# A first hand-synchronised kernel for four residual graph layers, with explicit semaphores on every engine, an eight-slot adjacency ring and eight shared PSUM banks

A Trainium2 kernel in raw Bass, reviewed for correctness before it was run.

## The reference

~~~python
import numpy as np
import jax
import jax.numpy as jnp
def _softmax(x, axis=-1):
    return jax.nn.softmax(x, axis=axis)
def _gelu(x):
    return jax.nn.gelu(x, approximate=True)
def _silu(x):
    return jax.nn.silu(x)
def _sigmoid(x):
    return jax.nn.sigmoid(x)
def _layernorm(x, axis=-1, eps=1e-05):
    m = jnp.mean(x, axis=axis, keepdims=True)
    v = jnp.var(x, axis=axis, keepdims=True)
    return (x - m) / jnp.sqrt(v + eps)
def _scatter_add(tgt, idx, src, axis=0):
    return tgt.at[idx].add(src)
def _segment_sum(src, seg, n):
    return jax.ops.segment_sum(src, seg, n)
kernel_name = 'mk_adj_resnorm_d4_adj_r2_f84c0d'
def setup_inputs(seed: int=0):
    np.random.seed(seed)
    _w = jnp.asarray
    def _rec_inputs():
        import jax
        import jax.numpy as jnp
        _gk = jax.random.key(seed)
        x = -0.0005207 + 1.001 * jax.random.normal(jax.random.fold_in(_gk, 1), (4096, 128), jnp.float32)
        _a = jax.random.bernoulli(jax.random.fold_in(_gk, 2), 0.00390625, (4096, 4096))
        _a = jnp.logical_or(_a, jnp.eye(4096, dtype=bool))
        _af = _a.astype(jnp.float32)
        _af = _af * jax.random.uniform(jax.random.fold_in(_gk, 3), (4096, 4096), jnp.float32, 0.05, 0.00012207)
        adj = _af
        return (x, adj)
    x, adj = _rec_inputs()
    def _L0_gnn_setup():
        import jax, jax.numpy as jnp
        import numpy as np
        N_NODES = 4096
        D_FEAT = 128
        key = jax.random.key(seed)
        k1, k2, k3, k4, k5 = jax.random.split(key, 5)
        X = jax.random.normal(k1, (N_NODES, D_FEAT), dtype=jnp.float32)
        A_hat = jax.random.uniform(k2, (N_NODES, N_NODES), dtype=jnp.float32) / N_NODES
        w_global = jax.random.uniform(k3, (1,), dtype=jnp.float32)
        w_local = jax.random.uniform(k4, (N_NODES,), dtype=jnp.float32)
        W_agg = jax.random.normal(k5, (D_FEAT, D_FEAT), dtype=jnp.float32) / np.sqrt(D_FEAT)
        return {'X': X, 'A_hat': A_hat, 'w_global': w_global, 'w_local': w_local, 'W_agg': W_agg}
    _L0_gnn_all = _L0_gnn_setup()
    _L0_gnn_in = {k: v for k, v in _L0_gnn_all.items() if k in ('w_global', 'w_local', 'W_agg')}
    del _L0_gnn_all
    def _L1_gnn_setup():
        import jax, jax.numpy as jnp
        import numpy as np
        N = 4096
        D = 128
        DENSITY = 0.02
        key = jax.random.key(seed)
        k1, k2, k3, k4 = jax.random.split(key, 4)
        inputs = jax.random.normal(k1, (N, D), dtype=jnp.float32)
        vals = jax.random.uniform(k2, (N, N), dtype=jnp.float32, minval=0.1, maxval=1.0)
        mask = jax.random.uniform(k3, (N, N), dtype=jnp.float32) < DENSITY
        adj = jnp.where(mask, vals, 0.0)
        H_v = 0.1 * jax.random.normal(k4, (D, 1), dtype=jnp.float32)
        return {'inputs': inputs, 'adj': adj, 'H_v': H_v}
    _L1_gnn_all = _L1_gnn_setup()
    _L1_gnn_in = {k: v for k, v in _L1_gnn_all.items() if k in ('H_v',)}
    del _L1_gnn_all
    def _L2_gnn_setup():
        import jax, jax.numpy as jnp
        import numpy as np
        N = 10000
        D = 128
        F = 128
        K = F // 8
        key = jax.random.key(seed)
        k1, k2, k3, k4, k5 = jax.random.split(key, 5)
        h = jax.random.normal(k1, (N, D), dtype=jnp.float32)
        adj = jax.random.uniform(k2, (N, N), dtype=jnp.float32)
        W1 = jax.random.normal(k3, (D, K), dtype=jnp.float32) * 0.05
        W2 = jax.random.normal(k4, (K, D, F), dtype=jnp.float32) * 0.05
        b = jax.random.normal(k5, (K, F), dtype=jnp.float32) * 0.05
        return {'h': h, 'adj': adj, 'W1': W1, 'W2': W2, 'b': b}
    _L2_gnn_all = _L2_gnn_setup()
    _L2_gnn_in = {k: v for k, v in _L2_gnn_all.items() if k in ('W1', 'W2', 'b')}
    del _L2_gnn_all
    def _L3_gnn_setup():
        import jax, jax.numpy as jnp
        import numpy as np
        N_NODES = 8192
        D_FEAT = 128
        key = jax.random.key(seed)
        k1, k2, k3 = jax.random.split(key, 3)
        x = jax.random.normal(k1, (N_NODES, D_FEAT), dtype=jnp.float32)
        adj_matrix = jax.random.uniform(k2, (N_NODES, N_NODES), dtype=jnp.float32) / N_NODES
        W = jax.random.normal(k3, (D_FEAT, D_FEAT), dtype=jnp.float32) / np.sqrt(D_FEAT)
        b = jnp.zeros((D_FEAT,), dtype=jnp.float32)
        return {'x': x, 'adj_matrix': adj_matrix, 'W': W, 'b': b}
    _L3_gnn_all = _L3_gnn_setup()
    _L3_gnn_in = {k: v for k, v in _L3_gnn_all.items() if k in ('W', 'b')}
    del _L3_gnn_all
    return {'x': x, 'adj': adj, 'L0_gnn_w_global': _L0_gnn_in['w_global'], 'L0_gnn_w_local': _L0_gnn_in['w_local'], 'L0_gnn_W_agg': _L0_gnn_in['W_agg'], 'L1_gnn_H_v': _L1_gnn_in['H_v'], 'L2_gnn_W1': _L2_gnn_in['W1'], 'L2_gnn_W2': _L2_gnn_in['W2'], 'L2_gnn_b': _L2_gnn_in['b'], 'L3_gnn_W': _L3_gnn_in['W'], 'L3_gnn_b': _L3_gnn_in['b']}
def reference(x, adj, L0_gnn_w_global, L0_gnn_w_local, L0_gnn_W_agg, L1_gnn_H_v, L2_gnn_W1, L2_gnn_W2, L2_gnn_b, L3_gnn_W, L3_gnn_b):
    import jax
    import jax.numpy as jnp
    def _L0_gnn_ref(X, A_hat, w_global, w_local, W_agg):
        import jax, jax.numpy as jnp
        import numpy as np
        N_NODES = 4096
        D_FEAT = 128
        agg = jax.nn.relu(A_hat @ X @ W_agg)
        s = (jax.nn.sigmoid(w_global) * jax.nn.sigmoid(w_local))[:, None]
        return s * agg + X - s * X
    def _L1_gnn_ref(inputs, adj, H_v):
        import jax, jax.numpy as jnp
        import numpy as np
        N = 4096
        D = 128
        DENSITY = 0.02
        scores = jnp.squeeze(inputs @ H_v, -1)
        mask = adj != 0.0
        logits = adj * scores[None, :]
        neg = jnp.asarray(jnp.finfo(logits.dtype).min, logits.dtype)
        logits = jnp.where(mask, logits, neg)
        m = jnp.max(logits, axis=1, keepdims=True)
        e = jnp.where(mask, jnp.exp(logits - m), 0.0)
        s = jnp.sum(e, axis=1, keepdims=True)
        weights = e / jnp.where(s > 0, s, 1.0)
        return weights @ inputs
    def _L2_gnn_ref(h, adj, W1, W2, b):
        import jax, jax.numpy as jnp
        import numpy as np
        N = 10000
        D = 128
        F = 128
        K = F // 8
        node = h @ W1
        hw = jnp.einsum('nc,kcf->nkf', h, W2)
        x = jnp.einsum('nk,nkf->nf', node, hw)
        x = adj @ x
        x = x + node @ b
        return jax.nn.relu(x)
    def _L3_gnn_ref(x, adj_matrix, W, b):
        import jax, jax.numpy as jnp
        import numpy as np
        N_NODES = 8192
        D_FEAT = 128
        h = jnp.einsum('nd,ed->ne', x, W) + b
        return jnp.matmul(adj_matrix, h)
    x = _layernorm(x + _L0_gnn_ref(x, adj, L0_gnn_w_global, L0_gnn_w_local, L0_gnn_W_agg), axis=-1)
    x = _layernorm(x + _L1_gnn_ref(x, adj, L1_gnn_H_v), axis=-1)
    x = _layernorm(x + _L2_gnn_ref(x, adj, L2_gnn_W1, L2_gnn_W2, L2_gnn_b), axis=-1)
    x = _layernorm(x + _L3_gnn_ref(x, adj, L3_gnn_W, L3_gnn_b), axis=-1)
    return x
_drawn_inputs = setup_inputs
def setup_inputs(seed=0):
    import zlib
    import numpy as np
    out = dict(_drawn_inputs(seed))
    spreads = {'L3_gnn_b': (0.0, 0.1)}
    factors = {'L0_gnn_w_local': 8.0, 'L1_gnn_H_v': 4.178}
    for name, (base, spread) in spreads.items():
        noise = np.random.default_rng([zlib.crc32(name.encode()), seed]).standard_normal(out[name].shape)
        drawn = base * np.exp(spread * noise) if base else spread * noise
        out[name] = jnp.asarray(drawn.astype(out[name].dtype))
    for name, factor in factors.items():
        out[name] = (out[name] * factor).astype(out[name].dtype)
    return out
~~~

## The kernel

A first version; none has passed the check yet.

The kernel runs all four layers in one launch, keeping node features in SBUF and streaming the 4096x4096 adjacency through an eight-slot ring. Layer 0 and half of layers 2 and 3 go group by group; the other half multiplies four row groups at once against wide slices. Layer 1 builds a masked softmax from row tiles scaled by 2^-80, transposes it on the tensor engine and weighs the features. The projections, bias terms and transposes of one group are interleaved with the products of the next, so that the tensor engine stays busy.

~~~python
from contextlib import ExitStack
import concourse.bass as bass
from concourse import mybir
F32 = mybir.dt.float32
BF16 = mybir.dt.bfloat16
ALU = mybir.AluOpType
ACT = mybir.ActivationFunctionType
P = 128
N = 4096
D = 128
TILES = N // P
GT = 4
GN = GT * P
GROUPS = N // GN
SLOT = 2048
RING = 8
CHUNKS = RING
K = 16
EPS = 1e-5
BIG = 2.0 ** 80
def build(nc, x, adj_rows, adj_cols, w_global, w_local, w_agg, h_v, w1, w2, b2, w3t, b3, out):
    with ExitStack() as ctx:
        def sb(name, shape, dt=F32):
            return ctx.enter_context(nc.sbuf_tensor(name, shape, dt))
        def sem(name):
            return ctx.enter_context(nc.semaphore(name))
        XA = sb("XA", [P, TILES * D])
        XB = sb("XB", [P, TILES * D])
        SG = sb("SG", [P, TILES * D])
        ring = sb("ring", [P, RING, SLOT])
        eT = sb("eT", [P, TILES, GN])
        prod = [eT[:, 4 * i:4 * i + 4, :].rearrange("p a (b f) -> p (a b) f", f=D) for i in range(2)]
        w2_sb = sb("w2_sb", [P, K * D])
        penalty = w2_sb[:, :].bitcast(BF16)
        acc_sb = sb("acc_sb", [P, 4, GN])
        y = sb("y", [P, GT, D])
        xn = sb("xn", [P, GT, D])
        xT_sb = sb("xT_sb", [P, GN])
        ident = sb("ident", [P, P])
        wagg_sb = sb("wagg_sb", [D, D])
        w3t_sb = sb("w3t_sb", [D, D])
        w1_sb = sb("w1_sb", [D, K])
        b2_sb = sb("b2_sb", [K, D])
        b3_sb = sb("b3_sb", [1, D])
        ones_row = sb("ones_row", [1, P])
        hv_sb = sb("hv_sb", [D, 1])
        hv_wide = sb("hv_wide", [D, P])
        gate = sb("gate", [P, TILES + 1])
        gate4 = sb("gate4", [P, GT])
        stats = sb("stats", [P, GT, 6])
        mv = sb("mv", [P, GT, 2])
        var4 = sb("var4", [P, GT])
        rstd = sb("rstd", [P, GT])
        minus_half = sb("minus_half", [P, GT])
        row_max = sb("row_max", [P, GT])
        neg_max = sb("neg_max", [P, GT])
        row_sum = sb("row_sum", [P, GT])
        has_edge = sb("has_edge", [P, GT])
        inv_sum = sb("inv_sum", [P, GT])
        node_all = sb("node_all", [P, TILES * K])
        node_cur = sb("node_cur", [P, 2, K])
        node4 = sb("node4", [P, GT * K])
        nodeT_sb = sb("nodeT_sb", [K, GN])
        acc = ctx.enter_context(nc.psum_tensor("acc", [P, 4, GN], F32))
        turn = ctx.enter_context(nc.psum_tensor("turn", [P, 2, GN], F32))
        nat = ctx.enter_context(nc.psum_tensor("nat", [P, GN], F32))
        xT = ctx.enter_context(nc.psum_tensor("xT", [P, GN], F32))
        nodeps = xT[:, 256:256 + K]
        landed = [sem(f"landed{i}") for i in range(RING)]
        x_landed = [sem(f"x_landed{i}") for i in range(4)]
        small_landed = sem("small_landed")
        w2_landed = sem("w2_landed")
        slot_free = sem("slot_free")
        stored = sem("stored")
        ident_zero = sem("ident_zero")
        consts = sem("consts")
        gate_exp = sem("gate_exp")
        gate_step = sem("gate_step")
        hv_ready = sem("hv_ready")
        acc_done = sem("acc_done")
        acc_saved = sem("acc_saved")
        nat_done = sem("nat_done")
        nat_read = sem("nat_read")
        y_part = sem("y_part")
        y_done = sem("y_done")
        stats_done = sem("stats_done")
        aggr_done = sem("aggr_done")
        var_done = sem("var_done")
        rstd_done = sem("rstd_done")
        x_done = sem("x_done")
        xT_done = sem("xT_done")
        xT_saved = sem("xT_saved")
        xn_kept = sem("xn_kept")
        small_done = sem("small_done")
        small_saved = sem("small_saved")
        pen_done = sem("pen_done")
        scaled = sem("scaled")
        max_done = sem("max_done")
        negmax_done = sem("negmax_done")
        exp_done = sem("exp_done")
        turned = sem("turned")
        evicted = sem("evicted")
        edge_done = sem("edge_done")
        recip_done = sem("recip_done")
        inv_done = sem("inv_done")
        p_xT = sem("p_xT")
        p_xT_saved = sem("p_xT_saved")
        p_node = sem("p_node")
        p_node_saved = sem("p_node_saved")
        p_hw = sem("p_hw")
        p_hw_read = sem("p_hw_read")
        mix_done = sem("mix_done")
        node4_done = sem("node4_done")
        nodeT_done = sem("nodeT_done")
        nodeT_saved = sem("nodeT_saved")
        def tile(buf, t):
            return buf[:, t * D:(t + 1) * D]
        def group(buf, g):
            return buf[:, bass.ds(g * GN, GN)]
        def pair(r):
            return ring[:, 2 * r:2 * r + 2, :].rearrange("p a n -> p (a n)")
        def products(it, slots):
            return it * RING + slots
        block = ctx.enter_context(nc.Block())
        @block.sync
        def _(sp):
            def load(it, c, src, before="product"):
                if before == "product":
                    sp.wait_ge(slot_free, products(it - 1, c + 1))
                elif before == "turns":
                    sp.wait_ge(turned, (it - GROUPS - 1) * (GT * CHUNKS) + 4 * (c + 1))
                sp.dma_start(ring[:, c, :].rearrange("p (a n) -> p a n", a=src.shape[1]), src).then_inc(landed[c], 16)
            def columns(g, c):
                return adj_cols[g, :, c * SLOT:(c + 1) * SLOT].rearrange("p (a n) -> p a n", a=1) if isinstance(g, int) \
                    else adj_cols[bass.ds(g, 1), :, c * SLOT:(c + 1) * SLOT].rearrange("o p n -> p o n")
            def wide(t):
                cols = slice(t * GN, (t + 1) * GN) if isinstance(t, int) else bass.ds(t * GN, GN)
                return adj_cols[0:4, :, cols].rearrange("g p n -> p g n")
            def rows(t, half):
                return adj_rows[bass.ds(t, 1), :, half * SLOT:(half + 1) * SLOT].rearrange("o p n -> p o n")
            for c in range(CHUNKS):
                load(0, c, columns(0, c), before="nothing")
            with sp.Fori(1, GROUPS) as g:
                for c in range(CHUNKS):
                    load(g, c, columns(g, c))
            for c in range(CHUNKS):
                load(GROUPS, c, rows(c // 2, c % 2))
            with sp.Fori(1, GROUPS) as g:
                for c in range(CHUNKS):
                    load(g + GROUPS, c, rows(g * GT + c // 2, c % 2), before="turns")
            sp.wait_ge(max_done, TILES)
            sp.dma_start(w2_sb[:, :], w2).then_inc(w2_landed, 16)
            for layer in (2, 3):
                for c in range(CHUNKS):
                    if layer == 2:
                        load(2 * GROUPS, c, wide(c), before="turns")
                    else:
                        load((layer - 1) * GROUPS, c, wide(c))
                with sp.Fori(1, 4) as m:
                    for c in range(CHUNKS):
                        load(m + (layer - 1) * GROUPS, c, wide(m * CHUNKS + c))
                with sp.Fori(4, GROUPS) as g:
                    for c in range(CHUNKS):
                        load(g + (layer - 1) * GROUPS, c, columns(g, c))
            with sp.Fori(0, GROUPS) as g:
                sp.wait_ge(x_done, g + (3 * GROUPS + 1))
                sp.dma_start(out[bass.ds(g, 1), :, :, :].rearrange("o t p d -> p (o t) d"),
                             group(XA, g).rearrange("p (t d) -> p t d", d=D)).then_inc(stored, 16)
            sp.wait_ge(stored, 16 * GROUPS)
        @block.gpsimd
        def _(pool):
            pool.memset(ident[:, :], 0.0).then_inc(ident_zero, 1)
            pool.memset(minus_half[:, :], -0.5).then_inc(consts, 1)
            pool.memset(ones_row[:, :], 1.0).then_inc(consts, 1)
            pool.wait_ge(ident_zero, 1)
            pool.affine_select(out=ident[:, :], in_=ident[:, :], compare_op=ALU.not_equal, fill=1.0, base=0,
                               pattern=[[-1, P]], channel_multiplier=1).then_inc(consts, 1)
            pool.wait_ge(consts, 3)
            with pool.Fori(0, 4 * GROUPS) as e:
                pool.wait_ge(var_done, e + 1)
                pool.tensor_tensor(rstd[:, :], var4[:, :], minus_half[:, :], ALU.pow).then_inc(rstd_done, 1)
        @block.scalar
        def _(act):
            for i in range(4):
                w = TILES * D // 4
                act.dma_start(XA[:, i * w:(i + 1) * w], x[:, i * w:(i + 1) * w]).then_inc(x_landed[i], 16)
            for dst, src in ((gate[:, 0:TILES], w_local), (gate[:, TILES:TILES + 1], w_global), (wagg_sb[:, :], w_agg),
                             (hv_sb[:, :], h_v), (w1_sb[:, :], w1), (b2_sb[:, :], b2), (w3t_sb[:, :], w3t),
                             (b3_sb[:, :], b3)):
                act.dma_start(dst, src).then_inc(small_landed, 16)
            act.wait_ge(small_landed, 16 * 8)
            act.activation(gate[:, :], gate[:, :], ACT.Exp, scale=-1.0).then_inc(gate_exp, 1)
            def save_acc(complete, value, bank, k=0, turned_back=None):
                act.wait_ge(complete, value)
                if turned_back is not None:
                    act.wait_ge(nat_done, turned_back)
                act.activation(acc_sb[:, k, :], bank, ACT.Copy).then_inc(acc_saved, 1)
            def save_xT(n):
                act.wait_ge(xT_done, n + 1)
                act.wait_ge(small_done, n)
                act.activation(xT_sb[:, :], xT[:, :], ACT.Copy).then_inc(xT_saved, 1)
            def keep_xn(e, n, dst):
                act.wait_ge(x_done, e + 1)
                act.activation(dst, xn[:, :, :].rearrange("p t d -> p (t d)"), ACT.Copy).then_inc(xn_kept, 1)
            def bank_of(b):
                return acc[:, bass.ds(b, 1), :].rearrange("p o n -> p (o n)")
            def layer0(g, first=False):
                save_acc(slot_free, products(g, RING), acc[:, 0, :] if first else bank_of(g % 4),
                         turned_back=None if first else g)
                keep_xn(g, g, group(XB, g))
                act.wait_ge(xT_done, g + 1)
                if not first:
                    act.wait_ge(small_done, g)
                act.activation(xT_sb[:, :], xT[:, :], ACT.Copy).then_inc(xT_saved, 1)
                act.wait_ge(small_done, g + 1)
                act.activation(group(SG, g), turn[:, 0, :], ACT.Copy, scale=1.0 / BIG).then_inc(small_saved, 1)
            layer0(0, first=True)
            with act.Fori(1, GROUPS) as g:
                layer0(g)
            def exponential(g, r, first=False):
                act.wait_ge(negmax_done, g * GT + (r + 1))
                if r == 0 and not first:
                    act.wait_ge(inv_done, g)
                act.activation(pair(r), pair(r), ACT.Exp, bias=neg_max[:, r:r + 1], scale=BIG,
                               accum_out=row_sum[:, r:r + 1]).then_inc(exp_done, 1)
            def evict(g, r):
                for c in range(CHUNKS):
                    act.wait_ge(turned, g * (GT * CHUNKS) + (r * CHUNKS + c + 1))
                    act.activation(eT[:, 4 * c:4 * c + 4, r * P:(r + 1) * P],
                                   turn[:, c % 2, :].rearrange("p (a n) -> p a n", a=4), ACT.Copy).then_inc(evicted, 1)
            def layer1(g, first=False, last=False):
                for r in range(GT):
                    if r < GT - 1:
                        exponential(g, r + 1)
                    elif not last:
                        exponential(g + 1, 0)
                    evict(g, r)
                    if r == 0 and not first:
                        save_acc(acc_done, g, bank_of((g + 3) % 4), turned_back=g + (GROUPS - 1))
            exponential(0, 0, first=True)
            layer1(0, first=True)
            with act.Fori(1, GROUPS - 1) as g:
                layer1(g)
            layer1(GROUPS - 1, last=True)
            save_acc(acc_done, GROUPS, acc[:, 3, :], turned_back=2 * GROUPS - 1)
            with act.Fori(0, TILES) as t:
                act.wait_ge(p_xT, t + 1)
                act.wait_ge(p_hw, t * 4)
                act.activation(xT_sb[:, 0:P], xT[:, 0:P], ACT.Copy).then_inc(p_xT_saved, 1)
            def layer2(g):
                act.wait_ge(nodeT_done, g)
                act.activation(node4[:, :], node_all[:, bass.ds(g * (GT * K), GT * K)], ACT.Copy).then_inc(node4_done, 1)
                save_acc(slot_free, products(GROUPS + 3, RING), bank_of(g), turned_back=g + 2 * GROUPS)
                act.wait_ge(nodeT_done, g + 1)
                act.wait_ge(nat_done, g + 2 * GROUPS)
                act.activation(nodeT_sb[:, :], xT[0:K, :], ACT.Copy).then_inc(nodeT_saved, 1)
            def layer2_rest(g):
                save_xT(g + GROUPS)
                act.wait_ge(small_done, g + (GROUPS + 1))
                act.activation(group(XB, g), turn[:, 0, :], ACT.Copy).then_inc(small_saved, 1)
            with act.Fori(0, 4) as g:
                layer2(g)
                layer2_rest(g)
            act.wait_ge(nat_done, 2 * GROUPS + 4)
            for k in range(4):
                save_acc(slot_free, products(GROUPS + 4 + k, RING), acc[:, k, :], k)
            for g in range(4, GROUPS):
                act.wait_ge(nodeT_done, g)
                act.activation(node4[:, :], node_all[:, g * GT * K:(g + 1) * GT * K], ACT.Copy).then_inc(node4_done, 1)
                act.wait_ge(nodeT_done, g + 1)
                act.wait_ge(nat_done, g + 2 * GROUPS)
                act.activation(nodeT_sb[:, :], xT[0:K, :], ACT.Copy).then_inc(nodeT_saved, 1)
                layer2_rest(g)
            with act.Fori(0, 4) as g:
                save_acc(slot_free, products(2 * GROUPS + 3, RING), bank_of(g), turned_back=g + 3 * GROUPS)
            act.wait_ge(nat_done, 3 * GROUPS + 4)
            for k in range(4):
                save_acc(slot_free, products(2 * GROUPS + 4 + k, RING), acc[:, k, :], k)
        @block.tensor
        def _(pe):
            pe.wait_ge(consts, 3)
            def group_chunk(it, e, c, stationary, bank):
                if c == 0 and e is not None:
                    pe.wait_ge(acc_saved, e - 3)
                pe.wait_ge(landed[c], (it + 1) * 16)
                for a in range(4):
                    t = 4 * c + a
                    mm = pe.matmul(bank, tile(stationary, t), ring[:, c, a * GN:(a + 1) * GN],
                                   start=(t == 0), stop=(t == TILES - 1))
                mm.then_inc(slot_free, 1)
            def turn_back(e, k, weight, extra=False):
                pe.wait_ge(acc_saved, e + 1)
                if not (isinstance(e, int) and e == 0):
                    pe.wait_ge(nat_read, e)
                for q in range(GT):
                    mm = pe.matmul(nat[:, q * D:(q + 1) * D], acc_sb[:, k, q * P:(q + 1) * P], weight[:, :],
                                   start=True, stop=not extra)
                    if extra:
                        mm = pe.matmul(nat[:, q * D:(q + 1) * D], nodeT_sb[:, q * P:(q + 1) * P], b2_sb[:, :],
                                       start=False, stop=True)
                mm.then_inc(nat_done, 1)
            def turn_x(e, n):
                pe.wait_ge(x_done, e + 1)
                for q in range(GT):
                    mm = pe.transpose(xT[:, q * P:(q + 1) * P], xn[:, q, :], ident[:, :])
                mm.then_inc(xT_done, 1)
            def scores(g):
                pe.wait_ge(xT_saved, g + 1)
                if not (isinstance(g, int) and g == 0):
                    pe.wait_ge(small_saved, g)
                pe.matmul(turn[:, 0, :], hv_wide[:, :], xT_sb[:, :], start=True, stop=True).then_inc(small_done, 1)
            pe.wait_ge(small_landed, 16 * 8)
            pe.wait_ge(hv_ready, 1)
            for c in range(CHUNKS):
                if c % 2 == 0:
                    pe.wait_ge(x_landed[c // 2], 16)
                group_chunk(0, None, c, XA, acc[:, 0, :])
            def layer0(g, four_ago):
                bank = acc[:, bass.ds(g % 4, 1), :].rearrange("p o n -> p (o n)")
                for c in range(CHUNKS):
                    if c == 0 and four_ago:
                        pe.wait_ge(acc_saved, g - 3)
                    group_chunk(g, None, c, XA, bank)
                    if c == 1:
                        turn_back(g - 1, 0, wagg_sb)
                    if c == 4:
                        turn_x(g - 1, g - 1)
                    if c == 6:
                        scores(g - 1)
            with pe.Fori(1, 4) as g:
                layer0(g, four_ago=False)
            with pe.Fori(4, GROUPS) as g:
                layer0(g, four_ago=True)
            turn_back(GROUPS - 1, 0, wagg_sb)
            turn_x(GROUPS - 1, GROUPS - 1)
            scores(GROUPS - 1)
            pe.wait_ge(small_saved, GROUPS)
            def turn_rows(g, r, c):
                if c == 0:
                    pe.wait_ge(exp_done, g * GT + (r + 1))
                if not (isinstance(g, int) and g == 0 and r == 0 and c < 2):
                    pe.wait_ge(evicted, g * (GT * CHUNKS) + (r * CHUNKS + c - 1))
                for a in range(4):
                    mm = pe.transpose(turn[:, c % 2, a * P:(a + 1) * P],
                                      pair(r)[:, (4 * c + a) * P:(4 * c + a + 1) * P], ident[:, :])
                mm.then_inc(turned, 1)
            def weigh(g, c, bank):
                if c == 0:
                    pe.wait_ge(acc_saved, g + (GROUPS - 3))
                pe.wait_ge(evicted, g * (GT * CHUNKS) + ((GT - 1) * CHUNKS + c + 1))
                for a in range(4):
                    t = 4 * c + a
                    mm = pe.matmul(bank, tile(XB, t), eT[:, t, :], start=(t == 0), stop=(t == TILES - 1))
                if c == CHUNKS - 1:
                    mm.then_inc(acc_done, 1)
            def layer1(g, first=False):
                for r in range(GT):
                    for c in range(CHUNKS):
                        if r == 0 and not first:
                            weigh(g - 1, c, acc[:, bass.ds((g + 3) % 4, 1), :].rearrange("p o n -> p (o n)"))
                        turn_rows(g, r, c)
                    if r == 1 and not first:
                        turn_back(g + (GROUPS - 1), 0, ident)
            pe.wait_ge(xn_kept, GROUPS)
            layer1(0, first=True)
            with pe.Fori(1, GROUPS) as g:
                layer1(g)
            for c in range(CHUNKS):
                weigh(GROUPS - 1, c, acc[:, 3, :])
            def turn_tile(t):
                if t >= TILES - GT:
                    pe.wait_ge(x_done, 2 * GROUPS)
                elif t == 0:
                    pe.wait_ge(x_done, 2 * GROUPS - 1)
                if t >= 1:
                    pe.wait_ge(p_xT_saved, t)
                pe.transpose(xT[:, 0:P], tile(XA, t), ident[:, :]).then_inc(p_xT, 1)
            def node(t):
                pe.wait_ge(p_xT_saved, t + 1)
                if t >= 1:
                    pe.wait_ge(p_node_saved, t)
                pe.matmul(nodeps, xT_sb[:, 0:P], w1_sb[:, :], start=True, stop=True).then_inc(p_node, 1)
            def bases(t, c):
                n = 4 * t + c
                if n >= 2:
                    pe.wait_ge(p_hw_read, n - 1)
                pe.matmul(turn[:, c % 2, :], xT_sb[:, 0:P], w2_sb[:, c * GN:(c + 1) * GN],
                          start=True, stop=True).then_inc(p_hw, 1)
            pe.wait_ge(evicted, TILES * CHUNKS)
            pe.wait_ge(w2_landed, 16)
            for t in range(2):
                turn_tile(t)
                node(t)
                for c in range(4):
                    bases(t, c)
            turn_back(2 * GROUPS - 1, 0, ident)
            for t in range(TILES):
                if t + 2 < TILES:
                    turn_tile(t + 2)
                pe.wait_ge(landed[t % RING], 16 * (2 * GROUPS + t // RING + 1))
                pe.wait_ge(mix_done, t + 1)
                for k in range(4):
                    mm = pe.matmul(acc[:, k, :], tile(SG, t), ring[:, t % RING, k * GN:(k + 1) * GN],
                                   start=(t == 0), stop=(t == TILES - 1))
                    if k == 3:
                        mm.then_inc(slot_free, 1)
                    if t + 2 < TILES:
                        if k == 0:
                            node(t + 2)
                        bases(t + 2, k)
            def turn_node(g):
                pe.wait_ge(node4_done, g + 1)
                if not isinstance(g, int):
                    pe.wait_ge(xT_saved, g + GROUPS)
                for q in range(GT):
                    mm = pe.transpose(xT[0:K, q * P:(q + 1) * P], node4[:, q * K:(q + 1) * K], ident[:, :])
                mm.then_inc(nodeT_done, 1)
            def project(g):
                pe.wait_ge(xT_saved, g + (GROUPS + 1))
                pe.wait_ge(small_saved, g + GROUPS)
                for q in range(GT):
                    pe.matmul(turn[:, 0, q * D:(q + 1) * D], xT_sb[:, q * P:(q + 1) * P], w3t_sb[:, :],
                              start=True, stop=False)
                    mm = pe.matmul(turn[:, 0, q * D:(q + 1) * D], ones_row[:, :], b3_sb[:, :],
                                   start=False, stop=True)
                mm.then_inc(small_done, 1)
            with pe.Fori(4, GROUPS) as g:
                bank = acc[:, bass.ds(g - 4, 1), :].rearrange("p o n -> p (o n)")
                for c in range(CHUNKS):
                    group_chunk(g + 2 * GROUPS, g + 2 * GROUPS, c, SG, bank)
                    if c == 0:
                        turn_node(g - 4)
                    if c == 1:
                        pe.wait_ge(nodeT_saved, g - 3)
                        turn_back(g + (2 * GROUPS - 4), 0, ident, extra=True)
                    if c == 4:
                        turn_x(g + (2 * GROUPS - 4), 0)
                    if c == 6:
                        project(g - 4)
            pe.wait_ge(acc_saved, 3 * GROUPS)
            for t in range(TILES):
                if t < 12:
                    g = 4 + t // 3
                    if t % 3 == 0:
                        turn_node(g)
                        pe.wait_ge(nodeT_saved, g + 1)
                        turn_back(g + 2 * GROUPS, g - 4, ident, extra=True)
                    if t % 3 == 2:
                        turn_x(g + 2 * GROUPS, 0)
                if 3 <= t <= 12 and t % 3 == 0:
                    project(3 + t // 3)
                pe.wait_ge(small_saved, GROUPS + t // GT + 1)
                pe.wait_ge(landed[t % RING], 16 * (3 * GROUPS + t // RING + 1))
                for k in range(4):
                    mm = pe.matmul(acc[:, k, :], tile(XB, t), ring[:, t % RING, k * GN:(k + 1) * GN],
                                   start=(t == 0), stop=(t == TILES - 1))
                    if k == 3:
                        mm.then_inc(slot_free, 1)
            with pe.Fori(4, GROUPS) as g:
                bank = acc[:, bass.ds(g - 4, 1), :].rearrange("p o n -> p (o n)")
                for c in range(CHUNKS):
                    group_chunk(g + 3 * GROUPS, g + 3 * GROUPS, c, XB, bank)
                    if c == 2:
                        turn_back(g + (3 * GROUPS - 4), 0, ident)
            for k in range(4):
                turn_back(3 * GROUPS + 4 + k, k, ident)
        @block.vector
        def _(dve):
            flat_y = y[:, :, :].rearrange("p t d -> p (t d)")
            def normalise(e, dst):
                for q in range(GT):
                    bn = dve.bn_stats(stats[:, q, :], y[:, q, :])
                bn.then_inc(stats_done, 1)
                dve.wait_ge(stats_done, e + 1)
                for q in range(GT):
                    bn = dve.bn_aggr(mv[:, q, :], stats[:, q, :])
                bn.then_inc(aggr_done, 1)
                dve.wait_ge(aggr_done, e + 1)
                dve.tensor_scalar(var4[:, :], mv[:, :, 1], EPS, None, ALU.add).then_inc(var_done, 1)
                dve.wait_ge(rstd_done, e + 1)
                for q in range(GT):
                    ts = dve.tensor_scalar(dst(q), y[:, q, :], mv[:, q, 0:1], rstd[:, q:q + 1],
                                           ALU.subtract, ALU.mult)
                ts.then_inc(x_done, 1)
            def in_xn(q):
                return xn[:, q, :]
            dve.wait_ge(small_landed, 16 * 8)
            dve.tensor_copy(hv_wide[:, :], hv_sb[:, 0:1].to_broadcast([D, P])).then_inc(hv_ready, 1)
            dve.wait_ge(gate_exp, 1)
            dve.tensor_scalar(gate[:, :], gate[:, :], 1.0, None, ALU.add).then_inc(gate_step, 1)
            dve.wait_ge(gate_step, 1)
            dve.reciprocal(gate[:, :], gate[:, :]).then_inc(gate_step, 1)
            dve.wait_ge(gate_step, 2)
            dve.tensor_scalar(gate[:, 0:TILES], gate[:, 0:TILES], gate[:, TILES:TILES + 1], None,
                              ALU.mult).then_inc(gate_step, 1)
            dve.wait_ge(gate_step, 3)
            def layer0(g, first=False):
                dve.tensor_copy(gate4[:, :], gate[:, bass.ds(g * GT, GT)]).then_inc(y_part, 1)
                dve.wait_ge(nat_done, g + 1)
                dve.scalar_tensor_tensor(out=flat_y, in0=nat[:, :], scalar=0.0, in1=group(XA, g),
                                         op0=ALU.max, op1=ALU.subtract).then_inc(nat_read, 1)
                dve.wait_ge(nat_read, g + 1)
                dve.wait_ge(y_part, g * 2 + 1)
                for q in range(GT):
                    ts = dve.tensor_scalar(y[:, q, :], y[:, q, :], gate4[:, q:q + 1], None, ALU.mult)
                ts.then_inc(y_part, 1)
                dve.wait_ge(y_part, g * 2 + 2)
                dve.scalar_tensor_tensor(out=flat_y, in0=group(XA, g), scalar=2.0, in1=flat_y,
                                         op0=ALU.mult, op1=ALU.add).then_inc(y_done, 1)
                if not first:
                    dve.wait_ge(xn_kept, g)
                dve.wait_ge(y_done, g + 1)
                normalise(g, in_xn)
            layer0(0, first=True)
            with dve.Fori(1, GROUPS) as g:
                layer0(g)
            def logits(g, r, first=False):
                if r % 4 == 0 and first:
                    dve.wait_ge(small_saved, GROUPS)
                n = g * GT + r
                for half in range(2):
                    dve.wait_ge(landed[2 * r + half], (g + GROUPS + 1) * 16)
                if not first:
                    dve.wait_ge(max_done, n)
                dve.tensor_scalar(penalty, pair(r), 0.0, -1.0, ALU.is_equal, ALU.mult).then_inc(pen_done, 1)
                dve.tensor_tensor(pair(r), pair(r), SG[:, :], ALU.mult).then_inc(scaled, 1)
                dve.wait_ge(pen_done, n + 1)
                dve.wait_ge(scaled, n + 1)
                dve.tensor_tensor_reduce(pair(r), pair(r), penalty, 1.0, -3.0e38, ALU.add, ALU.max,
                                         row_max[:, r:r + 1]).then_inc(max_done, 1)
                dve.wait_ge(max_done, n + 1)
                if not (first or (isinstance(g, int) and g == 0)):
                    dve.wait_ge(exp_done, n - (GT - 1))
                dve.tensor_scalar(neg_max[:, r:r + 1], row_max[:, r:r + 1], -BIG, None,
                                  ALU.mult).then_inc(negmax_done, 1)
            def edges(g):
                if not (isinstance(g, int) and g == 0):
                    dve.wait_ge(inv_done, g)
                dve.tensor_scalar(has_edge[:, :], row_max[:, :], -0.5, None, ALU.is_gt).then_inc(edge_done, 1)
            def inverse(g):
                dve.wait_ge(exp_done, g * GT + GT)
                dve.wait_ge(edge_done, g + 1)
                dve.reciprocal(inv_sum[:, :], row_sum[:, :]).then_inc(recip_done, 1)
                dve.wait_ge(recip_done, g + 1)
                dve.tensor_tensor(inv_sum[:, :], inv_sum[:, :], has_edge[:, :], ALU.mult).then_inc(inv_done, 1)
            def finish1(g):
                e = g + GROUPS
                dve.wait_ge(nat_done, e + 1)
                dve.wait_ge(inv_done, g + 1)
                dve.tensor_copy(xn[:, :, :].rearrange("p t d -> p (t d)"), group(XB, g)).then_inc(y_part, 1)
                dve.wait_ge(y_part, g + (2 * GROUPS + 1))
                for q in range(GT):
                    st = dve.scalar_tensor_tensor(out=y[:, q, :], in0=nat[:, q * D:(q + 1) * D],
                                                  scalar=inv_sum[:, q:q + 1], in1=xn[:, q, :],
                                                  op0=ALU.mult, op1=ALU.add)
                st.then_inc(nat_read, 1)
                dve.wait_ge(nat_read, e + 1)
                normalise(e, lambda q: XA[:, bass.ds(g * GN + q * D, D)])
            dve.wait_ge(xn_kept, GROUPS)
            logits(0, 0, first=True)
            for r in range(1, GT):
                logits(0, r)
            edges(0)
            def layer1(g):
                logits(g, 0)
                inverse(g - 1)
                for r in range(1, GT):
                    logits(g, r)
                edges(g)
                finish1(g - 1)
            with dve.Fori(1, GROUPS) as g:
                layer1(g)
            inverse(GROUPS - 1)
            def mixture(t):
                dve.wait_ge(p_node, t + 1)
                dve.tensor_copy(node_cur[:, 0, :], nodeps)
                dve.tensor_copy(node_all[:, bass.ds(t * K, K)], nodeps).then_inc(p_node_saved, 1)
                dve.wait_ge(p_node_saved, t + 1)
                for c in range(4):
                    dve.wait_ge(p_hw, t * 4 + (c + 1))
                    dve.tensor_tensor(prod[0][:, 4 * c:4 * c + 4, :],
                                      turn[:, c % 2, :].rearrange("p (k f) -> p k f", k=4),
                                      node_cur[:, 0, 4 * c:4 * c + 4].rearrange("p (k o) -> p k o", o=1).to_broadcast([P, 4, D]),
                                      ALU.mult).then_inc(p_hw_read, 1)
                dve.wait_ge(p_hw_read, t * 4 + 4)
                dve.tensor_reduce(SG[:, bass.ds(t * D, D)], prod[0].rearrange("p k f -> p f k"),
                                  mybir.AxisListType.X, ALU.add).then_inc(mix_done, 1)
            dve.wait_ge(acc_done, GROUPS)
            mixture(0)
            mixture(1)
            finish1(GROUPS - 1)
            with dve.Fori(2, TILES) as t:
                mixture(t)
            def finish2(g):
                e = g + 2 * GROUPS
                dve.wait_ge(nat_done, e + 1)
                dve.scalar_tensor_tensor(out=flat_y, in0=nat[:, :], scalar=0.0, in1=group(XA, g),
                                         op0=ALU.max, op1=ALU.add).then_inc(nat_read, 1)
                dve.wait_ge(nat_read, e + 1)
                dve.wait_ge(xT_done, g + GROUPS)
                normalise(e, in_xn)
                dve.wait_ge(x_done, e + 1)
                dve.tensor_copy(group(XA, g), xn[:, :, :].rearrange("p t d -> p (t d)")).then_inc(y_part, 1)
            with dve.Fori(0, GROUPS) as g:
                finish2(g)
            def finish3(g):
                e = g + 3 * GROUPS
                dve.wait_ge(nat_done, e + 1)
                dve.tensor_tensor(flat_y, nat[:, :], group(XA, g), ALU.add).then_inc(nat_read, 1)
                dve.wait_ge(nat_read, e + 1)
                normalise(e, lambda q: XA[:, bass.ds(g * GN + q * D, D)])
            dve.wait_ge(y_part, 4 * GROUPS)
            with dve.Fori(0, GROUPS) as g:
                finish3(g)
_OUT = (GROUPS, GT, P, D)
def kernel(**inputs):
    import numpy as np
    import concourse.bacc as bacc
    from concourse.bass_utils import run_bass_kernel_spmd as run
    a = {k: np.asarray(v) for k, v in inputs.items()}
    adj = a["adj"]
    laid = {
        "x": a["x"].reshape(TILES, P, D).transpose(1, 0, 2).reshape(P, TILES * D),
        "adj_rows": adj.reshape(TILES, P, N),
        "adj_cols": adj.reshape(GROUPS, GN, TILES, P).transpose(0, 3, 2, 1).reshape(GROUPS, P, TILES * GN),
        "w_global": np.broadcast_to(a["L0_gnn_w_global"].reshape(1, 1), (P, 1)),
        "w_local": a["L0_gnn_w_local"].reshape(TILES, P).T,
        "w_agg": a["L0_gnn_W_agg"],
        "h_v": a["L1_gnn_H_v"],
        "w1": a["L2_gnn_W1"],
        "w2": a["L2_gnn_W2"].transpose(1, 0, 2).reshape(D, K * D),
        "b2": a["L2_gnn_b"],
        "w3t": a["L3_gnn_W"].T,
        "b3": a["L3_gnn_b"].reshape(1, D),
    }
    nc = bacc.Bacc("TRN2", target_bir_lowering=False, num_devices=1)
    arrays, args = {}, []
    for name, value in laid.items():
        value = np.ascontiguousarray(value)
        arrays[f"in_{name}"] = value
        args.append(nc.dram_tensor(f"in_{name}", value.shape, mybir.dt.from_np(value.dtype), kind="ExternalInput").ap())
    args.append(nc.dram_tensor("out", _OUT, F32, kind="ExternalOutput").ap())
    build(nc, *args)
    r = run(nc, [arrays], core_ids=[0])
    return r.results[0]["out"].reshape(N, D)
~~~

## The check

The check is the build for the chip, then a run in the instruction-level simulator with its race detector on. The run must end, and the outputs must be finite and agree with the reference within bounds. The ways it can end:

A. it passes
B. a data race: two accesses to the same memory (SBUF, PSUM or DRAM) that nothing orders, a PSUM bank conflict among them
C. a semaphore race: a wait that different increments can meet, or an increment or clear that is not ordered with a wait and can change what the wait sees
D. deadlock or hang: instructions wait on each other for ever, whether the build finds the cycle, the simulator stops, or the run times out
E. NaN or inf turns up in an output or on the way
F. wrong values: finite, but they differ from the reference by more than the check allows
G. a read of memory that was never written or still holds another tile's data, or an access out of bounds
H. the build refuses the kernel: no space, an operand or instruction that the hardware rules do not allow, or a check of the builder such as low-precision accumulation
I. the chip stops the program with an error

## The review, before the run

**Space.** SBUF adds up to about 211,500 bytes per partition, under the roughly 208 KiB that the Trainium skill's "SBUF" page gives as usable. PSUM is 4 + 2 + 1 + 1 = 8 banks.

**Ring.** Layer 1 never increments `slot_free`. The loads allow for this with `(layer - 1) * GROUPS`, so layer 2's `products(it - 1, c + 1)` starts from 64. For layer 1, `turned >= (g-1)*32 + 4*(c+1)` is exactly the last transpose of that slot. `landed` counts (9, 17, 25 fills) match their waits. Safe.

**Layer 0.** Bank `g % 4` is guarded by `acc_saved >= g-3`. `nat` is guarded by `nat_read`, and `xT` by the earlier `xT_saved` wait in `scores`. PE's read of `xn` precedes the next `nat_done`, which DVE waits for. `XA` reaches DVE through PE's `x_landed` waits. Safe.

**Layer 1.** `eT` chunk c is rewritten only after `turned`, which follows `weigh(g-1, c)` in PE order. `row_sum` is guarded by `inv_done`, `neg_max` by `exp_done >= n-3`, and `penalty` by `max_done`. Masked entries become exp(-2^80) = 0, and the diagonal gives every row an edge. Safe.

**Mixture.** `nodeps` shares the `xT` bank with `turn_tile`. `bases(t, 3)` waits for `p_hw_read >= 4t+2`, which comes after DVE's copy of `nodeps`. `xT_sb` is held by `p_hw >= 4t`. Safe.

**Layer 2, looped half.** Each PE trip runs `turn_node(g-4)`, `turn_back`, `turn_x`, then `project(g-4)`. The next trip's `turn_node` therefore follows the projection. ACT's order (node4, `acc`, nodeT, xT, projection copy) agrees.

**Layer 2, unrolled tail: least trust.** PE interleaves groups 4 to 7 into layer 3's wide products:

- t = 0: `turn_node(4)` and `turn_back(20, ...)`
- t = 2: `turn_x(20, 0)`
- t = 3: `turn_node(5)` and its `turn_back`, and only then `project(3 + t // 3)`, which is `project(4)`

`turn_node(5)` begins with `pe.wait_ge(node4_done, g + 1)`, so it needs `node4_done >= 6`. ACT gives four increments in its loop, the fifth for g = 4, and the sixth at the head of its g = 5 trip.

ACT runs in order, so `layer2_rest(4)` must finish before that sixth increment. That function contains `act.wait_ge(small_done, g + (GROUPS + 1))`, which is `small_done >= 13`.

`small_done` has 8 increments from `scores` and 4 from `project(0)` to `project(3)`, which makes 12. The thirteenth is `project(4)`, which stands behind `turn_node(5)` in PE's stream.

So PE waits on `node4_done` (5, needs 6) and ACT waits on `small_done` (12, needs 13). No other engine increments either semaphore. DVE then stops in `finish2(5)` on `nat_done >= 22`, and SP stops on `slot_free`.

Everything before this point is reachable. `pe.wait_ge(acc_saved, 3 * GROUPS)` is met by 16 + 4 + 4 saves, and the products of t = 0 to 2 need only `small_saved >= 9`. Emitting `project(g - 1)` before `turn_node(g)` would break the cycle here; the existing wait of `project` on `xT_saved` would also protect `xT`.

**Other doubts.** DVE relies on its own order for a write after a read: `penalty` reads `pair(r)` and the next instruction overwrites it in place. That is normally accepted, since all read-after-write pairs carry waits. `ALU.pow` in a GpSimd `tensor_tensor`, and register expressions such as `g % 4`, are small build risks. Each semaphore has a single producer or is waited on only for its total.

**Numerics and layout.** `adj_cols`, `w2`, `w3t` and the output order match the reference. bn statistics use the population variance. The 2^-80 scaling stays in normal fp32.

Chances: A 3%, B 7%, C 1%, D 82%, E 1%, F 1%, G 1%, H 4%, I 0%.

Forecast: D

## The result

The version deadlocked.

~~~text
DeadlockException: Deadlock detected!
simulate(): machine quiescent with 16 timeline(s) still parked — deadlock:
  core 0 I-1106: parked on SemWait { wait: SyncWait { sync_type: semaphore, id: 135, ant_name: Some("small_done"), wait_mode: sem_ge_imm, wait_value: Some(13), wait_reg: None }, receive_overhead_ns: 8 }
  core 0 I-1108: parked on DeviceAcquire { device: Engine { engine: Activation, component: WAIT_STAGE }, role: OTHER, parts: DeviceParts { mask: 65535, mode: 0 } }
  core 0 I-1110: parked on DeviceAcquire { device: Engine { engine: Activation, component: WAIT_STAGE }, role: OTHER, parts: DeviceParts { mask: 65535, mode: 0 } }
  core 0 I-2671: parked on DeviceAcquire { device: Engine { engine: PE, component: WAIT_STAGE }, role: OTHER, parts: DeviceParts { mask: 65535, mode: 0 } }
  core 0 I-2671: parked on SemWait { wait: SyncWait { sync_type: semaphore, id: 154, ant_name: Some("node4_done"), wait_mode: sem_ge_imm, wait_value: Some(6), wait_reg: None }, receive_overhead_ns: 29 }
  core 0 I-2672: parked on DeviceAcquire { device: Engine { engine: PE, component: WAIT_STAGE }, role: OTHER, parts: DeviceParts { mask: 65535, mode: 0 } }
  core 0 I-2673: parked on DeviceAcquire { device: Engine { engine: PE, component: WAIT_STAGE }, role: OTHER, parts: DeviceParts { mask: 65535, mode: 0 } }
  core 0 I-2674: parked on DeviceAcquire { device: Engine { engine: PE, component: WAIT_STAGE }, role: OTHER, parts: DeviceParts { mask: 65535, mode: 0 } }
  core 0 I-2677: parked on DeviceAcquire { device: Engine { engine: PE, component: WAIT_STAGE }, role: OTHER, parts: DeviceParts { mask: 65535, mode: 0 } }
  core 0 I-3569: parked on SemWait { wait: SyncWait { sync_type: semaphore, id: 114, ant_name: Some("slot_free"), wait_mode: sem_ge_reg, wait_value: None, wait_reg: Some("SP_tmp_473") }, receive_overhead_ns: 0 }
  core 0 I-3627: parked on SemWait { wait: SyncWait { sync_type: semaphore, id: 123, ant_name: Some("nat_done"), wait_mode: sem_ge_reg, wait_value: None, wait_reg: Some("DVE_tmp_3426") }, receive_overhead_ns: 11 }
  core 0 I-640: parked on SemWait { wait: SyncWait { sync_type: semaphore, id: 129, ant_name: Some("var_done"), wait_mode: sem_ge_reg, wait_value: None, wait_reg: Some("Pool_tmp_637") }, receive_overhead_ns: 35 }
  core 0 I-641: parked on DeviceAcquire { device: Engine { engine: Pool, component: WAIT_STAGE }, role: OTHER, parts: DeviceParts { mask: 65535, mode: 0 } }
  Core 0: PE waits for ACT, ACT waits for PE.
  The program has branches, so an instruction said to be still to come may never run.
[cut]
~~~

## The repair

A later version passed the same check. Against the failing version:

~~~diff
--- before.py
+++ after.py
@@ -100,6 +100,7 @@
         exp_done = sem("exp_done")
         turned = sem("turned")
         evicted = sem("evicted")
+        waited = sem("waited")
         edge_done = sem("edge_done")
         recip_done = sem("recip_done")
         inv_done = sem("inv_done")
@@ -199,7 +200,7 @@
                 act.wait_ge(xT_done, n + 1)
                 act.wait_ge(small_done, n)
                 act.activation(xT_sb[:, :], xT[:, :], ACT.Copy).then_inc(xT_saved, 1)
-            def keep_xn(e, n, dst):
+            def keep_xn(e, dst):
                 act.wait_ge(x_done, e + 1)
                 act.activation(dst, xn[:, :, :].rearrange("p t d -> p (t d)"), ACT.Copy).then_inc(xn_kept, 1)
             def bank_of(b):
@@ -207,7 +208,7 @@
             def layer0(g, first=False):
                 save_acc(slot_free, products(g, RING), acc[:, 0, :] if first else bank_of(g % 4),
                          turned_back=None if first else g)
-                keep_xn(g, g, group(XB, g))
+                keep_xn(g, group(XB, g))
                 act.wait_ge(xT_done, g + 1)
                 if not first:
                     act.wait_ge(small_done, g)
@@ -255,6 +256,7 @@
                 act.wait_ge(nat_done, g + 2 * GROUPS)
                 act.activation(nodeT_sb[:, :], xT[0:K, :], ACT.Copy).then_inc(nodeT_saved, 1)
             def layer2_rest(g):
+                keep_xn(g + 2 * GROUPS, group(XA, g))
                 save_xT(g + GROUPS)
                 act.wait_ge(small_done, g + (GROUPS + 1))
                 act.activation(group(XB, g), turn[:, 0, :], ACT.Copy).then_inc(small_saved, 1)
@@ -439,6 +441,8 @@
                         project(g - 4)
             pe.wait_ge(acc_saved, 3 * GROUPS)
             for t in range(TILES):
+                if 3 <= t <= 12 and t % 3 == 0:
+                    project(3 + t // 3)
                 if t < 12:
                     g = 4 + t // 3
                     if t % 3 == 0:
@@ -447,8 +451,6 @@
                         turn_back(g + 2 * GROUPS, g - 4, ident, extra=True)
                     if t % 3 == 2:
                         turn_x(g + 2 * GROUPS, 0)
-                if 3 <= t <= 12 and t % 3 == 0:
-                    project(3 + t // 3)
                 pe.wait_ge(small_saved, GROUPS + t // GT + 1)
                 pe.wait_ge(landed[t % RING], 16 * (3 * GROUPS + t // RING + 1))
                 for k in range(4):
@@ -472,6 +474,7 @@
                     bn = dve.bn_stats(stats[:, q, :], y[:, q, :])
                 bn.then_inc(stats_done, 1)
                 dve.wait_ge(stats_done, e + 1)
+                dve.sem_inc(waited, 1)
                 for q in range(GT):
                     bn = dve.bn_aggr(mv[:, q, :], stats[:, q, :])
                 bn.then_inc(aggr_done, 1)
@@ -526,6 +529,7 @@
                 dve.tensor_tensor(pair(r), pair(r), SG[:, :], ALU.mult).then_inc(scaled, 1)
                 dve.wait_ge(pen_done, n + 1)
                 dve.wait_ge(scaled, n + 1)
+                dve.sem_inc(waited, 1)
                 dve.tensor_tensor_reduce(pair(r), pair(r), penalty, 1.0, -3.0e38, ALU.add, ALU.max,
                                          row_max[:, r:r + 1]).then_inc(max_done, 1)
                 dve.wait_ge(max_done, n + 1)
@@ -545,13 +549,12 @@
                 dve.tensor_tensor(inv_sum[:, :], inv_sum[:, :], has_edge[:, :], ALU.mult).then_inc(inv_done, 1)
             def finish1(g):
                 e = g + GROUPS
+                dve.wait_ge(x_done, e)
                 dve.wait_ge(nat_done, e + 1)
                 dve.wait_ge(inv_done, g + 1)
-                dve.tensor_copy(xn[:, :, :].rearrange("p t d -> p (t d)"), group(XB, g)).then_inc(y_part, 1)
-                dve.wait_ge(y_part, g + (2 * GROUPS + 1))
                 for q in range(GT):
                     st = dve.scalar_tensor_tensor(out=y[:, q, :], in0=nat[:, q * D:(q + 1) * D],
-                                                  scalar=inv_sum[:, q:q + 1], in1=xn[:, q, :],
+                                                  scalar=inv_sum[:, q:q + 1], in1=XB[:, bass.ds(g * GN + q * D, D)],
                                                   op0=ALU.mult, op1=ALU.add)
                 st.then_inc(nat_read, 1)
                 dve.wait_ge(nat_read, e + 1)
@@ -598,18 +601,18 @@
                                          op0=ALU.max, op1=ALU.add).then_inc(nat_read, 1)
                 dve.wait_ge(nat_read, e + 1)
                 dve.wait_ge(xT_done, g + GROUPS)
+                dve.wait_ge(xn_kept, g + GROUPS)
                 normalise(e, in_xn)
-                dve.wait_ge(x_done, e + 1)
-                dve.tensor_copy(group(XA, g), xn[:, :, :].rearrange("p t d -> p (t d)")).then_inc(y_part, 1)
             with dve.Fori(0, GROUPS) as g:
                 finish2(g)
             def finish3(g):
                 e = g + 3 * GROUPS
+                dve.wait_ge(x_done, e)
                 dve.wait_ge(nat_done, e + 1)
                 dve.tensor_tensor(flat_y, nat[:, :], group(XA, g), ALU.add).then_inc(nat_read, 1)
                 dve.wait_ge(nat_read, e + 1)
                 normalise(e, lambda q: XA[:, bass.ds(g * GN + q * D, D)])
-            dve.wait_ge(y_part, 4 * GROUPS)
+            dve.wait_ge(xn_kept, 2 * GROUPS)
             with dve.Fori(0, GROUPS) as g:
                 finish3(g)
 _OUT = (GROUPS, GT, P, D)
~~~

## Which parts matter

Each of these was run through the same check:

- the repair without its part at lines 475 to 529 (from `for q in range(GT):`) of the failing version: passed the check
- only the part of the repair at lines 442 to 451 (from `if t < 12:`) of the failing version: failed with a data race ("RaceCondition: Single-core race (core 0) / WRITE(y) without proper synchronization with prior op READ(y) which is DVE instruction #847, but this WRITE is only synchronized with DVE instructions through #846. / Prior Instruction I-3489 : DVE TensorScalarPtr wait:S[rstd_done]>=R[DVE_tmp_3466] out=[dt.float32@XA_set:R[DVE_tmp_3474][[4096, 128], [1, 128]]] in=[dt.float32@y_set:[[512, 128], [1, 128]], dt.float32@mv_set:[[8, 128], [1, 1]], dt.float32@rstd_set:[[4, 128], [1, 1]]] op0=AluOpType.subtract reverse0=False op1=AluOpType.mult reverse1=False apply_tran")
- the repair without its part at lines 548 to 603 (from `dve.wait_ge(nat_done, e + 1)`) of the failing version: failed with a data race ("RaceCondition: Single-core race (core 0) / WRITE(XA) without proper synchronization with prior op WRITE(XA) which is DVE instruction #731, but this WRITE is only synchronized with DVE instructions through #730. / Prior Instruction I-3484 : DVE TensorCopy wait:S[x_done]>=R[DVE_tmp_3452] out=[dt.float32@XA_set:R[DVE_tmp_3460][[4096, 128], [1, 512]]] in=[dt.float32@xn_set:[[512, 128], [1, 512]]]  update:S[y_part]++1")
- only the part of the repair at lines 548 to 603 (from `dve.wait_ge(nat_done, e + 1)`) of the failing version: deadlocked, as before
- only the part of the repair at lines 608 to 612 (from `dve.wait_ge(nat_done, e + 1)`) of the failing version: deadlocked, as before
- the repair without its part at lines 442 to 451 (from `if t < 12:`) of the failing version: deadlocked, as before

## Why

The fault is the order of two lines in PE's unrolled layer 3 loop, `for t in range(TILES):`. For t = 3, 6 and 9 the next group's `turn_node(g)` comes first. `project(3 + t // 3)`, the previous group's projection, comes after it.

At t = 3, PE's code order is `turn_node(5)`, the wait on `nodeT_saved`, `turn_back(21, ...)`, then `project(4)`. ACT's code order is the trip g = 4 (`node4` copy, `nodeT_sb` copy, `layer2_rest(4)`), then the `node4` copy of g = 5.

The counts give both values in the tool text:

- **`node4_done`.** The four trips of `layer2(g)` give 4 and the unrolled trip g = 4 gives the fifth. `turn_node(5)` waits with `pe.wait_ge(node4_done, g + 1)`, so it needs 6. That is I-2671, parked on `wait_value: Some(6)`.
- **`small_done`.** `scores` gives 8 and `project(0)` to `project(3)` give 4, which makes 12. `layer2_rest(4)` waits with `act.wait_ge(small_done, g + (GROUPS + 1))`, so it needs 13. That is I-1106, parked on `wait_value: Some(13)`.

ACT does reach that wait. `turn_x(20, 0)` at t = 2 makes `xT_done` 13, and `save_xT(12)` needs `small_done` at only 12.

The sixth `node4_done` stands after the blocked wait in ACT's stream. The thirteenth `small_done` stands after the blocked wait in PE's stream. No other engine increments either semaphore, so neither wait can be met. SP on `slot_free`, DVE on `nat_done` and GpSimd on `var_done` are stopped as a result.

The looped half escapes this. There `turn_node(g-4)` at c = 0 and `project(g-4)` at c = 6 stand in the same trip, so each projection precedes the next group's `turn_node`.

**The repair.** Moving the two `project` lines above the `if t < 12:` block removes the deadlock. At t = 3 `project(4)` needs `xT_saved >= 13`, which `save_xT(12)` gives, and `small_saved >= 12`, which already holds. It raises `small_done` to 13, ACT finishes group 4 and posts the sixth `node4_done`. This is a cure by order; no wait was weakened. The repair without this part deadlocked as before.

**A second fault behind the first.** With only this part applied, the run fails on a race over `y`. The printed prior operation is a normalising `tensor_scalar` that writes `XA` at a register offset. By the code this fits successive trips of `finish3`. Its `tensor_tensor(flat_y, ...)` waits for `nat_done` but not for the previous trip's last `tensor_scalar`. In `finish1` of the failing version the `y_part` wait stands in between. The line that answers it in `finish3` is `dve.wait_ge(x_done, e)`; that line by itself beside the reordering is not run.

**The other parts.**

- The `waited` increments at lines 475 to 529 are not needed: the repair passed without them.
- The part at 548 to 603 does not break the deadlock alone. Without it the rest races on `XA`: the printed prior writer is the old `tensor_copy` of `finish2`, and the rest of the repair may make ACT's `keep_xn` write the same bytes. So it is needed with the moved copy. Whether the original copy was itself at fault is not shown.
- The part at 608 to 612 alone still deadlocks. The repair without it is not run.

The evidence does not settle which part the ACT hunks were counted with, the smallest passing change, or which instruction performs the racing write in either message.

## On a chip

By the code, the chip would hang too: each engine follows its own instruction stream, and both missing increments stand behind waits that only they could release. The Trainium skill's "Debugging Trainium Hangs" page lists an unsatisfiable set of semaphore waits among the kernel-level causes of a hang; no chip run is shown.

## The review in hindsight

The review was right, and its two numbers match the tool: `node4_done` needing 6 and `small_done` needing 13. The deciding step was to write out the unrolled tail by t, and to notice that `project(4)` follows `turn_node(5)`, while ACT's sixth increment follows `layer2_rest(4)`. It also proposed the reordering that the repair uses.

There is a real gap behind the first failure. With the order corrected alone, the check reports a race on `y`, and the review never followed `y` through `finish3`. It also said of writes after reads on DVE, "That is normally accepted", and backed this only with "all read-after-write pairs carry waits". The passing version keeps that pattern for `pair(r)`, so the check accepts it there, but it did not accept it for `y`.

For `y`, the code showed the gap. `layer0` and `finish2` are ordered through `x_done` waits on ACT or PE before the next `nat_done`, and `finish2` also waits for `x_done` on DVE itself before its copy. `finish3` writes `XA` directly, its `turn_back` calls wait only for `acc_saved` and `nat_read`, and so nothing carries the last `x_done` to the next write of `y`. The forecast asked for the first failure, so the letter was unaffected; the suggestion to swap the two lines was a cure for the deadlock only.

## What to carry to other kernels

When a software-pipelined loop is unrolled by hand with one stage carried into the next step, list each engine's waits and increments in code order for one boundary, with totals. A wait whose increment stands, in the other engine's stream, behind a wait on an increment that the first engine issues only after its own wait is a cycle when nothing else increments either semaphore, even where the looped form of the same stages is sound. After finding a first deadlock, keep tracing reused buffers past it: here the corrected order exposed a race on `y` that the stop had hidden.
